# A change to a kernel

A Trainium2 kernel in raw Bass. Each change is traced through the code before it is run; then its result is given, and at the end why.

## The inputs

The reference program's inputs, by name, type and shape:

~~~text
L0_attn_u: float32 [8, 512, 256]
L0_attn_in_proj_w: float32 [1552, 256]
L0_attn_conv_w: float32 [1024, 1, 4]
L0_attn_conv_b: float32 [1024]
L0_attn_dt_bias: float32 [8]
L0_attn_A_log: float32 [8]
L0_attn_D: float32 [8]
L0_attn_fc_D_w: float32 [8, 512]
L0_attn_norm_w: float32 [512]
L0_attn_out_proj_w: float32 [256, 512]
L0_ffn_Wr: float32 [256, 8]
L0_ffn_br: float32 [8]
L0_ffn_W1: float32 [8, 256, 1024]
L0_ffn_b1: float32 [8, 1024]
L0_ffn_W2: float32 [8, 1024, 256]
L0_ffn_b2: float32 [8, 256]
L1_attn_Wq: float32 [256, 256]
L1_attn_Wk: float32 [256, 256]
L1_attn_Wv: float32 [256, 256]
L1_attn_Wo: float32 [256, 256]
L1_attn_W_down_kv: float32 [256, 64]
L1_attn_W_up_k: float32 [64, 256]
L1_attn_W_up_v: float32 [64, 256]
L1_ffn_router_w: float32 [8, 256]
L1_ffn_router_b: float32 [8]
L1_ffn_experts_inter: float32 [7, 256, 1024]
L1_ffn_experts_out: float32 [7, 1024, 256]
~~~

## The kernel

This version passes the check below. Parts that the changes do not touch are left out, as marked.

~~~python
from contextlib import ExitStack
import concourse.bass as bass
from concourse import mybir
F32 = mybir.dt.float32
I32 = mybir.dt.int32
BF16 = mybir.dt.bfloat16
ALU = mybir.AluOpType
ACT = mybir.ActivationFunctionType
AX_X = mybir.AxisListType.X
P = 128
D = 256
KD = D // P
BATCH, SEQ = 8, 512
TOK = BATCH * SEQ
NT = TOK // P
CPB = SEQ // P
EPS = 1e-5
LEAST_NORMAL = 2.0 ** -126
NE = 8
# ... lines 20 to 23 left out
NH = 8
# ... lines 25 to 28 left out
L0_TILES = (TOK + NE * (P - 1)) // P
L0_ROWS = L0_TILES * P
L1_EXPERTS = NE - 1
CAP = TOK // NE
L1_ROWS = L1_EXPERTS * CAP
# ... lines 34 to 38 left out
class Space:
    def __init__(self, nc, name):
        self.nc, self.name = nc, name
        self.mem = ExitStack()
        self.sems = []
    def __enter__(self):
        return self
    def __exit__(self, failed, *a):
        self.mem.close()
        if failed is None:
            self.nc.clear_and_free_semaphores(self.sems)
            self.nc.all_engine_barrier()
        return False
    def sb(self, name, shape, dt=F32):
        return self.mem.enter_context(self.nc.sbuf_tensor(f"{self.name}_{name}", shape, dt))
    def psum(self, name, shape, dt=F32):
        return self.mem.enter_context(self.nc.psum_tensor(f"{self.name}_{name}", shape, dt))
    def sem(self, name):
        self.sems.append(self.nc.alloc_semaphore(name=f"{self.name}_{name}"))
        return self.sems[-1]
class Chain:
    def __init__(self, eng, sem, turn=0, per_turn=0, start=0):
        self.eng, self.sem, self.base, self.n, self.per_turn = eng, sem, turn * per_turn + start, 0, per_turn
# ... lines 62 to 64 left out
    def wait(self):
        self.eng.wait_ge(self.sem, self.base + self.n)
# ... lines 67 to 69 left out
    def end(self):
# ... lines 71 to 73 left out
class Choice:
    pass
def constants(nc, kept, C):
    C.ident = kept.enter_context(nc.sbuf_tensor("ident", [P, P], F32))
    C.before = kept.enter_context(nc.sbuf_tensor("before", [P, P], F32))
    C.after = kept.enter_context(nc.sbuf_tensor("after", [P, P], F32))
    C.ones = kept.enter_context(nc.sbuf_tensor("ones", [P, P], F32))
    C.half = kept.enter_context(nc.sbuf_tensor("minus_half", [P, NT], F32))
    with Space(nc, "const") as s, nc.Block() as block:
        filled = s.sem("filled")
        @block.gpsimd
        def _(pool):
            nc.gpsimd.memset(C.ident[:], 0.0).then_inc(filled, 1)
            nc.gpsimd.memset(C.before[:], 1.0).then_inc(filled, 1)
            nc.gpsimd.memset(C.after[:], 1.0).then_inc(filled, 1)
            nc.gpsimd.memset(C.ones[:], 1.0)
            nc.gpsimd.memset(C.half[:], -0.5)
            pool.wait_ge(filled, 3)
            nc.gpsimd.affine_select(out=C.ident[:], in_=C.ident[:], compare_op=ALU.not_equal, fill=1.0,
                                    base=0, pattern=[[-1, P]], channel_multiplier=1)
            nc.gpsimd.affine_select(out=C.before[:], in_=C.before[:], compare_op=ALU.is_gt, fill=0.0,
                                    base=0, pattern=[[1, P]], channel_multiplier=-1)
            nc.gpsimd.affine_select(out=C.after[:], in_=C.after[:], compare_op=ALU.is_gt, fill=0.0,
                                    base=0, pattern=[[-1, P]], channel_multiplier=1)
# ... lines 98 to 103 stand in the diff
        xT = s.sb("xT", [P, G, KD, SEQ])
        w = s.sb("w", [P, KD, width])
        stats = s.sb("stats", [P, G, CPB, 6])
        mean = s.sb("mean", [P, G, CPB])
# ... lines 108 to 114 left out
        x_in = [s.sem(f"x_in{g}") for g in range(G)]
        x_out = [s.sem(f"x_out{g}") for g in range(G)]
        got = s.sb("got", [P, G, CPB, D]) if merge else None
        gathered = [s.sem(f"gathered{g}") for g in range(G)]
# ... lines 119 to 123 left out
        xn_kept = [s.sem(f"xn_kept{g}") for g in range(G)]
# ... lines 125 to 129 left out
        def rows(dram, i, g):
            return dram[bass.ds((i * G + g) * SEQ, SEQ), :].rearrange("(c p) d -> p c d", p=P)
        with nc.Block() as block:
            @block.sync
            def _(sp):
                sp.dma_start(w[:], w_d.rearrange("(k p) n -> p k n", p=P)).then_inc(w_in, 16)
                for i in range(TURNS):
                    for g in range(G):
                        if i:
                            sp.wait_ge(xn_ready, ((i - 1) * G + g + 1) * CPB)
                        if i and merge:
                            sp.wait_ge(x_out[g], i * 16)
                        sp.dma_start(x[:, g], rows(x_d, i, g)).then_inc(x_in[g], 16)
                    for g in range(G):
                        if merge:
                            sp.wait_ge(merged, (i * G + g + 1) * CPB)
# ... lines 146 to 158 stand in the diff
                n_links = CPB + 5
                with dve.Fori(0, TURNS) as i:
                    c = Chain(dve, chain, i, G * n_links)
                    for g in range(G):
                        dve.wait_ge(x_in[g], (i + 1) * 16)
                        if merge:
                            dve.wait_ge(gathered[g], (i + 1) * CPB * 16)
                            for t in range(CPB):
                                at = (i * G + g) * CPB + t
                                nc.vector.scalar_tensor_tensor(
                                    out=x[:, g, t], in0=got[:, g, t],
                                    scalar=merge[3][:, bass.ds(at, 1)], in1=x[:, g, t],
                                    op0=ALU.mult, op1=ALU.add).then_inc(merged, 1)
# ... lines 172 to 176 left out
                        c.link(nc.vector.tensor_tensor(mean[:, g], even, odd, ALU.add))
                        c.link(nc.vector.tensor_tensor(diff[:, g], even, odd, ALU.subtract))
                        c.link(nc.vector.scalar_tensor_tensor(
                            out=spread[:, g], in0=stats[:, g, :, 2], scalar=D * EPS, in1=stats[:, g, :, 5],
                            op0=ALU.add, op1=ALU.add))
                        c.wait()
                        c.link(nc.vector.tensor_scalar(mean[:, g], mean[:, g], 0.5, None, ALU.mult))
                        c.link(nc.vector.scalar_tensor_tensor(
                            out=diff[:, g], in0=diff[:, g], scalar=0.25, in1=diff[:, g], op0=ALU.mult, op1=ALU.mult))
                        c.wait()
                        nc.vector.scalar_tensor_tensor(
# ... lines 188 to 194 stand in the diff
                                                    ALU.subtract, ALU.mult).then_inc(xn_ready, 1)
                    for g in range(G):
                        dve.wait_ge(logits_ready, i * G + g + 1)
                        nc.vector.tensor_copy(logits[:, bass.ds((i * G + g) * CPB, CPB), :], psL[g][:]).then_inc(logits_kept, 1)
                    c.end()
                dve.wait_ge(logits_kept, BATCH)
            @block.gpsimd
            def _(pool):
                def gather(i, g):
                    if i:
                        pool.wait_ge(merged, ((i - 1) * G + g + 1) * CPB)
                        pool.wait_ge(gathered[g], i * CPB * 16)
                    for t in range(CPB):
                        at = (i * G + g) * CPB + t
                        nc.gpsimd.indirect_dma_start(
                            out=got[:, g, t, :], out_offset=None, in_=merge[0],
                            in_offset=bass.IndirectOffsetOnAxis(ap=merge[1][:, at:at + 1], axis=0),
                            bounds_check=merge[2] - 1, oob_is_err=True).then_inc(gathered[g], 16)
# ... lines 213 to 216 left out
                if merge:
                    for g in range(G):
                        gather(0, g)
                    for i in range(TURNS):
                        for g in range(G):
                            roots(i, g)
                            if i + 1 < TURNS:
                                gather(i + 1, g)
                else:
                    with pool.Fori(0, TURNS) as i:
# ... lines 227 to 229 left out
            def _(pe):
                pe.wait_ge(w_in, 16)
                with pe.Fori(0, TURNS) as i:
                    for g in range(G):
                        pe.wait_ge(xn_ready, (i * G + g + 1) * CPB)
                        pe.wait_ge(xT_ready, i * G * KD)
                        for k in range(KD):
                            for t in range(CPB):
                                mm = nc.tensor.transpose(psT[g * KD + k][:, t * P:(t + 1) * P],
                                                         xn[:, g, t, k * P:(k + 1) * P], C.ident[:])
                            mm.then_inc(turned, 1)
                    for g in range(G):
                        pe.wait_ge(xT_ready, (i * G + g + 1) * KD)
                        pe.wait_ge(logits_kept, i * G)
                        for t in range(CPB):
                            for k in range(KD):
                                mm = nc.tensor.matmul(psL[g][:, t], xT[:, g, k, t * P:(t + 1) * P], w[:, k],
                                                      start=(k == 0), stop=(k == KD - 1))
                        mm.then_inc(logits_ready, 1)
            @block.scalar
            def _(act):
                with act.Fori(0, TURNS) as i:
                    for g in range(G):
                        act.wait_ge(xT_kept[g], i * 16)
                        act.wait_ge(logits_ready, i * G)
                        for k in range(KD):
                            act.wait_ge(turned, (i * G + g) * KD + k + 1)
                            nc.scalar.copy(xT[:, g, k], psT[g * KD + k][:]).then_inc(xT_ready, 1)
def route(nc, C, name, logits, bias_bc, xn_all, xs_d, first_layer, out):
    rows = L0_ROWS if first_layer else L1_ROWS
    picks = 1 if first_layer else 2
    per_p = rows // P * D
    ZW = per_p // 4
    with Space(nc, name) as s:
# ... lines 264 to 268 left out
        weight_i = s.sb("order_i", [P, NE], I32)
        order = s.sb("order", [P, NE])
        rowbase_i = s.sb("rowbase_i", [P, NE], I32)
        rowbase = s.sb("rowbase", [P, NE])
        tile_i = s.sb("tile_i", [P, L0_TILES], I32)
# ... lines 274 to 276 left out
        hot = [s.sb(f"hot{k}", [P, NT, NE]) for k in range(picks)]
        mask = s.sb("mask", [P, NT, NE])
        best = [s.sb(f"best{k}", [P, NT]) for k in range(picks)]
# ... lines 280 to 289 left out
        slot = s.sb("slot", [P, NT])
# ... lines 291 to 305 left out
        with nc.Block() as block:
            @block.sync
            def _(sp):
                sp.dma_start(bias[:], bias_bc).then_inc(bias_in, 16)
                sp.wait_ge(zeroed, 1)
                for q in range(4):
                    sp.dma_start(xs_flat[:, q * ZW:(q + 1) * ZW], zeros[:]).then_inc(filled[q], 16)
            @block.gpsimd
            def _(pool):
                nc.gpsimd.memset(zeros[:], 0.0).then_inc(zeroed, 1)
                nc.gpsimd.iota(weight_i[:], pattern=[[-1, NE]], base=NE, channel_multiplier=0).then_inc(counted, 1)
                nc.gpsimd.iota(rowbase_i[:], pattern=[[CAP, NE]], base=-L1_ROWS, channel_multiplier=0).then_inc(counted, 1)
                nc.gpsimd.iota(tile_i[:], pattern=[[1, L0_TILES]], base=0, channel_multiplier=0).then_inc(counted, 1)
                for q in range(4):
                    pool.wait_ge(filled[q], 16)
                for t in range(NT):
                    for k in range(picks):
                        if t == 0:
                            pool.wait_ge(placed, k + 1)
                        nc.gpsimd.indirect_dma_start(
                            out=xs_d, out_offset=bass.IndirectOffsetOnAxis(ap=out.slot[k][:, t:t + 1], axis=0),
                            in_=xn_all[:, t, :], in_offset=None,
                            bounds_check=rows - 1, oob_is_err=first_layer).then_inc(scattered, 16)
                pool.wait_ge(scattered, NT * picks * 16)
            @block.scalar
            def _(act):
                act.wait_ge(shifted, 1)
                nc.scalar.activation(prob[:], lb[:], ACT.Exp).then_inc(exped, 1)
            @block.tensor
            def _(pe):
                pe.wait_ge(chosen, 1)
                nc.tensor.matmul(ps_rank[:], C.before[:], mask[:], start=True, stop=True)
                nc.tensor.matmul(ps_tile[:], C.ones[:], mask[:], start=True, stop=True).then_inc(ranked, 1)
            @block.vector
            def _(dve):
# ... lines 341 to 370 left out
                else:
# ... lines 372 to 374 left out
                    v.tensor_tensor(mask[:], hot[0][:], hot[1][:], ALU.add).then_inc(chosen, 1)
# ... lines 376 to 415 left out
def time_steps(nc, C, logits, dt_bias_bc, a_log_bc, dt, a):
    N2 = 2 * NH
    with Space(nc, "steps") as s:
# ... lines 419 to 433 left out
        with nc.Block() as block:
            @block.sync
            def _(sp):
                sp.dma_start(bias[:], dt_bias_bc).then_inc(loaded, 16)
                sp.dma_start(neg_a[:], a_log_bc).then_inc(loaded, 16)
            @block.scalar
            def _(act):
                act.wait_ge(loaded, 32)
                nc.scalar.activation(neg_a[:], neg_a[:], ACT.Exp).then_inc(exped, 1)
                act.wait_ge(mag_ready, 1)
                nc.scalar.activation(u[:], mag[:], ACT.Exp, scale=-1.0).then_inc(exped, 1)
                act.wait_ge(w_ready, 1)
                nc.scalar.activation(lw[:], w[:], ACT.Ln).then_inc(logged, 1)
            @block.vector
            def _(dve):
# ... lines 449 to 456 left out
                v.tensor_scalar(w[:], u[:], 1.0, None, ALU.add).then_inc(w_ready, 1)
# ... lines 458 to 471 left out
def mamba(nc, C, xT_d, x_d, w, dt, a, out_d):
# ... lines 473 to 481 left out
    with Space(nc, "mamba") as s:
# ... lines 483 to 532 left out
        x_in = s.sem("x_in")
# ... lines 534 to 588 left out
        with nc.Block() as block:
            @block.sync
            def _(sp):
# ... lines 592 to 599 left out
                for i in range(BATCH):
# ... lines 601 to 603 left out
                    if i:
                        sp.wait_ge(o_ready, i * CPB)
                        sp.dma_start(out_d[(i - 1) * SEQ:i * SEQ, :].rearrange("(c p) d -> p c d", p=P), o[:]).then_inc(out_stored, 16)
                    sp.dma_start(x[:], x_d[i * SEQ:(i + 1) * SEQ, :].rearrange("(c p) d -> p c d", p=P)).then_inc(x_in, 16)
                sp.wait_ge(o_ready, BATCH * CPB)
                sp.dma_start(out_d[(BATCH - 1) * SEQ:BATCH * SEQ, :].rearrange("(c p) d -> p c d", p=P), o[:]).then_inc(out_stored, 16)
                sp.wait_ge(out_stored, BATCH * 16)
            @block.tensor
            def _(pe):
# ... lines 613 to 631 left out
                def turn(i, ahead):
# ... lines 633 to 645 left out
                    for q in range(3):
                        for d in range(2):
                            lhs = C.ones if q == 2 else tri[d] if q == 0 else tri[1 - d]
                            at = (q * 2 + d) * CPB * NH
# ... lines 650 to 823 left out
            def _(pool):
                nc.gpsimd.memset(xc[:, :, 0:1], 0.0)
                nc.gpsimd.memset(xc[:, :, XW - 1:XW], 0.0).then_inc(padded, 1)
                with pool.Fori(0, BATCH) as i:
                    def masked_a(u):
# ... lines 829 to 835 left out
                        nc.gpsimd.tensor_tensor(am[:, u % NA], tri[d][:].unsqueeze(1).to_broadcast([P, NH, P]),
                                                ab[:, d, t].unsqueeze(2).to_broadcast([P, NH, P]), ALU.mult).then_inc(am_ready, 1)
# ... lines 838 to 872 left out
            def _(dve):
# ... lines 874 to 879 left out
                with dve.Fori(0, BATCH) as i:
# ... lines 881 to 907 left out
                    v.tensor_tensor(near[:], xc[:, 0:DI // P, 0:SEQ], xc[:, 0:DI // P, 2:2 + SEQ], ALU.add).then_inc(near_ready, 1)
                    dve.wait_ge(fd_done, i + 1)
                    dve.wait_ge(xfd_ready, i * CPB)
                    v.tensor_tensor(fd[:], fd_ps, d_bc[:].unsqueeze(1).to_broadcast([P, CPB, NH]), ALU.add).then_inc(fd_ready, 1)
                    def grow(k):
                        for d in range(2):
# ... lines 914 to 922 left out
                            if k:
                                v.tensor_tensor(state[:, d, to], scaled[:, d], psO[d][:], ALU.add).then_inc(state_ready, 1)
                            else:
                                v.tensor_copy(state[:, d, to], psO[d][:]).then_inc(state_ready, 1)
                    def decays(u):
# ... lines 928 to 936 left out
                        v.tensor_tensor(L[:, u % 2], L[:, u % 2], Gm[:, d].unsqueeze(1).to_broadcast([P, NH, P]), ALU.mult).then_inc(L_ready, 1)
# ... lines 938 to 945 left out
                    def finish(t):
# ... lines 947 to 955 left out
                        v.tensor_tensor(y[:, b], psY[:], xfd[:, b], ALU.add).then_inc(y_read, 1)
# ... lines 957 to 960 left out
                        v.tensor_tensor(y[:, b], y[:, b], yo[:, 1 if t == 0 else 0], ALU.add).then_inc(summed, 1)
                        dve.wait_ge(summed, i * CPB + t + 1)
                        v.tensor_tensor(y[:, b], y[:, b], zs[:, t], ALU.mult).then_inc(gated, 1)
                    def outputs(t):
                        dve.wait_ge(bank_ready, i * USES + TAIL_AT + 2 * t + 2)
                        dve.wait_ge(rstd_ready, i * CPB + t + 1)
                        if t == 0:
                            dve.wait_ge(x_in, (i + 1) * 16)
                            dve.wait_ge(out_stored, i * 16)
                        v.scalar_tensor_tensor(out=o[:, t], in0=psA[(TAIL_AT + 1) % 2][:, 0:D], scalar=rstd[:, t:t + 1],
                                               in1=x[:, t], op0=ALU.mult, op1=ALU.add).then_inc(o_ready, 1)
# ... lines 972 to 989 left out
def one_expert_each(nc, C, w1_d, b1_bc, w2_d, b2_bc, tile_expert, xs_d, ys_d):
# ... lines 991 to 994 left out
    with Space(nc, "ffn0") as s:
# ... lines 996 to 1027 left out
        with nc.Block() as block:
            @block.sync
            def _(sp):
                sp.dma_start(w1[:].rearrange("p (e k n) -> p e k n", e=NE, k=KD),
                             w1_d.rearrange("e (k p) n -> p e k n", p=P)).then_inc(w1_in[0], 16)
                sp.dma_start(w2[:].rearrange("p (e k n) -> p e k n", e=NE, k=FT),
                             w2_d.rearrange("e (k p) n -> p e k n", p=P)).then_inc(w1_in[1], 16)
                sp.dma_start(b1[:], b1_bc).then_inc(bias_in, 16)
                sp.dma_start(b2[:], b2_bc).then_inc(bias_in, 16)
                for j in range(N + LAG):
                    if j < N:
                        if j >= 2:
                            sp.wait_ge(x_turned, j - 1)
                        sp.dma_start(xs[:, j % 2], xs_d[j * P:(j + 1) * P, :]).then_inc(xs_in[j % 2], 16)
                    done = j - LAG
                    if done >= 0:
                        sp.wait_ge(y_ready, done + 1)
                        sp.dma_start(ys_d[done * P:(done + 1) * P, :], y[:, done % 2]).then_inc(y_stored[done % 2], 16)
                sp.wait_ge(y_stored[0], (N + 1) // 2 * 16)
                sp.wait_ge(y_stored[1], N // 2 * 16)
            @block.tensor
            def _(pe):
# ... lines 1050 to 1055 left out
                def up(j, b):
                    at = nc.tensor.value_load(tile_expert[0:1, bass.ds(j, 1)], min_val=0, max_val=NE - 1)
# ... lines 1058 to 1060 left out
                    for hf in range(2):
                        for k in range(KD):
                            mm = nc.tensor.matmul(psH[2 * b + hf][:], xT[:, b, k],
                                                  w1[:, bass.ds(at * W1N + (k * DFF + hf * HALF), HALF)],
# ... lines 1065 to 1073 left out
                def down(j, b):
                    at = nc.tensor.value_load(tile_expert[0:1, bass.ds(j, 1)], min_val=0, max_val=NE - 1)
                    pe.wait_ge(hT_ready, j * 2 + 2)
                    pe.wait_ge(y_ready, j)
                    for f in range(FT):
                        mm = nc.tensor.matmul(psY[:], hT[:, b, f], w2[:, bass.ds(at * W2N + f * D, D)],
# ... lines 1080 to 1098 left out
            def _(act):
                def x_out(j, b):
                    act.wait_ge(x_turned, j + 1)
                    if not isinstance(j, int) or j >= 2:
                        act.wait_ge(up_done, (j - 1) * 2)
                    nc.scalar.copy(xT[:, b], psX[:]).then_inc(xT_ready, 1)
                def relu(j, b):
                    if not isinstance(j, int) or j >= 2:
                        act.wait_ge(down_done, j - 1)
                    for hf in range(2):
                        act.wait_ge(h_turned, j * 2 + hf + 1)
                        nc.scalar.activation(hT[:, b, 4 * hf:4 * hf + 4], psT[hf][:], ACT.Relu).then_inc(hT_ready, 1)
                x_out(0, 0)
                x_out(1, 1)
                relu(0, 0)
                def step(j, b):
                    x_out(j + 1, 1 - b)
                    relu(j, b)
                pairs(act, 1, N - 1, step)
                relu(N - 1, (N - 1) % 2)
            @block.vector
            def _(dve):
                v = nc.vector
                def hidden(j, b):
                    at = v.value_load(tile_expert[0:1, bass.ds(j, 1)], min_val=0, max_val=NE - 1)
                    if not isinstance(j, int) or j >= 2:
                        dve.wait_ge(h_turned, (j - 1) * 2)
                    for hf in range(2):
                        dve.wait_ge(up_done, j * 2 + hf + 1)
                        v.tensor_tensor(h[:, b, hf * HALF:(hf + 1) * HALF], psH[2 * b + hf][:],
                                        b1[:, bass.ds(at * DFF + hf * HALF, HALF)], ALU.add).then_inc(h_ready, 1)
                def result(j, b):
                    at = v.value_load(tile_expert[0:1, bass.ds(j, 1)], min_val=0, max_val=NE - 1)
# ... lines 1132 to 1134 left out
                    v.tensor_tensor(y[:, b], psY[:], b2[:, bass.ds(at * D, D)], ALU.add).then_inc(y_ready, 1)
                dve.wait_ge(bias_in, 32)
                hidden(0, 0)
                hidden(1, 1)
                def step(j, b):
                    hidden(j + 1, 1 - b)
                    result(j - 1, 1 - b)
# ... lines 1142 to 1169 stand in the diff
        w1 = s.sb("w1", [P, 2, KD, DFF])
        w2 = s.sb("w2", [P, 2, FT, D])
        xs = s.sb("xs", [P, 2, RT, D])
        xT = s.sb("xT", [P, 2, KD, CAP])
# ... lines 1174 to 1188 left out
        def all_experts(eng, step):
            with eng.Fori(0, N // 2) as i:
# ... lines 1191 to 1193 left out
        with nc.Block() as block:
            @block.sync
            def _(sp):
                for e in range(N):
                    b = e % 2
                    if e >= 2:
                        sp.wait_ge(down_done, (e - 1) * RT)
                    sp.dma_start(xs[:, b], xs_d[e * CAP:(e + 1) * CAP, :].rearrange("(t p) d -> p t d", p=P)).then_inc(xs_in[b], 16)
                    sp.dma_start(w1[:, b], w1_d[e].rearrange("(k p) n -> p k n", p=P)).then_inc(w_in[b], 16)
                    sp.dma_start(w2[:, b], w2_d[e].rearrange("(k p) n -> p k n", p=P)).then_inc(w_in[b], 16)
# ... lines 1204 to 1230 left out
            def _(act):
                def step(e, b):
                    for k in range(KD):
                        act.wait_ge(x_turned, e * KD + k + 1)
                        act.wait_ge(up_done, e * FT)
                        nc.scalar.copy(xT[:, b, k], psX[k][:]).then_inc(xT_ready, 1)
                    for f in range(FT):
                        act.wait_ge(up_done, e * FT + f + 1)
                        act.wait_ge(down_done, e * RT)
                        nc.scalar.activation(hT[:, f], psH[f % 4][:], ACT.Relu).then_inc(hT_ready, 1)
                all_experts(act, step)
            @block.vector
            def _(dve):
                def step(e, b):
                    for t in range(RT):
                        dve.wait_ge(down_done, e * RT + t + 1)
                        if t == 0:
                            dve.wait_ge(y_stored, e * 16)
                        nc.vector.tensor_copy(y[:, t], psY[t % 2][:]).then_inc(y_ready, 1)
                all_experts(dve, step)
            @block.gpsimd
            def _(pool):
                for e in range(N):
                    pool.wait_ge(y_ready, (e + 1) * RT)
                    pool.dma_start(ys_d[e * CAP:(e + 1) * CAP, :].rearrange("(t p) d -> p t d", p=P), y[:]).then_inc(y_stored, 16)
                pool.wait_ge(y_stored, N * 16)
PAIRS = [(0, 0), (0, 1), (1, 0), (1, 1), (0, 2), (2, 0), (1, 2), (2, 1)]
def project(nc, C, xT_d, w, qp_d, kp_d, v_all):
    with Space(nc, "proj") as s:
# ... lines 1260 to 1289 left out
        stored = [[s.sem(f"stored{j}{b}") for b in range(2)] for j in range(2)]
# ... lines 1291 to 1297 left out
        with nc.Block() as block:
            @block.sync
            def _(sp):
# ... lines 1301 to 1309 left out
                for b in range(BATCH + 1):
                    for j, dst, of in ((0, qp_d, b), (1, kp_d, b - 1)):
                        if 0 <= of < BATCH:
                            sp.wait_ge(low[j], of + 1)
                            sp.dma_start(dst[of].rearrange("a (m p) t -> p (a m) t", p=P),
                                         parts[:, j, of % 2].rearrange("p a m t -> p (a m) t")).then_inc(stored[j][of % 2], 16)
# ... lines 1316 to 1319 left out
                for j in range(2):
                    for slot in range(2):
                        sp.wait_ge(stored[j][slot], BATCH // 2 * 16)
            @block.tensor
            def _(pe):
                pe.wait_ge(w_in, 6 * 16)
                def step(b, slot, new, old):
                    if new:
# ... lines 1328 to 1335 left out
                        for m in range(KD):
                            for n, ww in enumerate((wk, wv)):
# ... lines 1338 to 1360 left out
            def _(act):
                def take_high(j, b, slot):
                    act.wait_ge(taken[j], b + 1)
                    act.wait_ge(stored[j][slot], (b - slot) * 8)
# ... lines 1365 to 1368 left out
                def keep_v(b, g):
                    act.wait_ge(v_done, b * 2 + g + 1)
                    nc.scalar.copy(v_all[:, bass.ds(b * CPB + 2 * g, 2), :], psV[:]).then_inc(v_ready, 1)
# ... lines 1372 to 1417 left out
            def _(pool):
                def take_low(j, b, slot):
                    pool.wait_ge(mid[j], b + 1)
                    nc.gpsimd.tensor_tensor(parts[:, j, slot, 2], rest[:, j, slot], parts[:, j, slot, 1], ALU.subtract).then_inc(low[j], 1)
                def step(b, slot, new, old):
                    if new:
                        take_low(0, b, slot)
# ... lines 1425 to 1431 stand in the diff
    SCORE, CLIP, FADE, EXP, MIX = 13, 12, 10, 5, -2
# ... lines 1433 to 1438 stand in the diff
        dist_i = s.sb("dist_i", [P, CPB, SEQ], I32)
        dist = s.sb("dist", [P, CPB, SEQ])
        qs = s.sb("qs", [P, 2, AH, SEQ], BF16)
# ... lines 1442 to 1447 left out
        total = s.sb("total", [P, 2, CPB])
        inv = s.sb("inv", [P, 2, CPB])
        pT = s.sb("pT", [P, NPT, CPB, P])
# ... lines 1451 to 1456 stand in the diff
        psO = [s.psum(f"psO{j}", [P, CPB, HW]) for j in range(2)]
        psE = s.psum("psE", [P, SEQ])
        wo_in = s.sem("wo_in")
        counted = s.sem("counted")
        chain0 = s.sem("chain0")
        dist_ready = s.sem("dist_ready")
# ... lines 1463 to 1468 stand in the diff
        shift_ready = s.sem("shift_ready")
        exped = s.sem("exped")
        turned = s.sem("turned")
        pT_ready = s.sem("pT_ready")
        mixed = s.sem("mixed")
# ... lines 1474 to 1484 left out
        with nc.Block() as block:
            @block.sync
            def _(sp):
                sp.dma_start(wo[:], wo_d.rearrange("(k p) n -> p k n", p=P)).then_inc(wo_in, 16)
                for b in range(BATCH + 1):
                    if b < BATCH:
                        if b >= 2:
                            sp.wait_ge(scored, (b - 1) * AH * CPB)
                        for j, (qa, kb) in enumerate(PAIRS):
                            for dst, src, part in ((qs, qp_d, qa), (ks, kp_d, kb)):
                                sp.dma_start(dst[HW * j:HW * (j + 1), b % 2],
                                             src[b, part].rearrange("(h e) t -> e h t", e=HW)).then_inc(stacked[b % 2], 16)
                    if b:
# ... lines 1498 to 1509 stand in the diff
                    g, t = u // CPB, u % CPB
                    if u >= 3:
                        pe.wait_ge(clip_done, n * U + u - 2)
# ... lines 1513 to 1516 left out
                    nc.tensor.matmul(psS[BANK[u]][:], qs[:, slot, bass.ds(hp * 2 + g, 1), t * P:(t + 1) * P].rearrange("p a t -> p (a t)"),
                                     ks[:, slot, bass.ds(hp * 2 + g, 1), :].rearrange("p a t -> p (a t)"),
# ... lines 1519 to 1526 left out
                def mix(n, b, hp, u):
# ... lines 1528 to 1531 left out
                    for q in range(CPB):
                        mm = nc.tensor.matmul(psO[g][:, t], pT[:, u % NPT, q],
                                              v_all[:, bass.ds(b * CPB + q, 1), bass.ds((hp * 2 + g) * HW, HW)].rearrange("p a e -> p (a e)"),
                                              start=(q == 0), stop=(q == CPB - 1))
                    mm.then_inc(mixed, 1)
# ... lines 1537 to 1543 left out
                def project_out(b, t):
                    pe.wait_ge(hT_ready, (b + 1) * KD)
                    pe.wait_ge(out_ready, b * CPB + t)
                    for k in range(KD):
                        mm = nc.tensor.matmul(psE[:, 0:D], hT[:, k, t * P:(t + 1) * P], wo[:, k],
                                              start=(k == 0), stop=(k == KD - 1))
                    mm.then_inc(out_done, 1)
                def pair(b, slot, hp, extra=lambda u: None):
                    n = b * TURNS + hp
                    for u in range(U):
# ... lines 1554 to 1556 left out
                        elif isinstance(hp, int) and hp == 0:
                            if not first(n):
                                mix(n - 1, b - 1, TURNS - 1, u + MIX + U)
                        else:
                            mix(n - 1, b, hp - 1, u + MIX + U)
                        far, at = divmod(u + SCORE, U)
                        if not over(n + far):
                            if isinstance(hp, int) and hp + far >= TURNS:
                                score(n + far, b + 1, 1 - slot, hp + far - TURNS, at)
                            else:
                                score(n + far, b, slot, hp + far, at)
                        extra(u)
                def batch(b, slot):
# ... lines 1570 to 1581 left out
                    with pe.Fori(2, TURNS - 2) as hp:
                        pair(b, slot, hp)
                    pair(b, slot, TURNS - 2)
                    pair(b, slot, TURNS - 1)
# ... lines 1586 to 1589 left out
                with pe.Fori(0, BATCH // 2 - 1) as i:
# ... lines 1591 to 1593 left out
                for u in range(U + MIX, U):
                    mix(PAIRS_ALL - 1, BATCH - 1, TURNS - 1, u)
# ... lines 1596 to 1600 left out
            def _(act):
# ... lines 1602 to 1611 left out
                def copy(n, u):
                    act.wait_ge(turned, n * U + u + 1)
                    if not first(n) or u >= NPT:
                        act.wait_ge(mixed, n * U + u + 1 - NPT)
# ... lines 1616 to 1620 left out
                def pair(n, b=None):
                    for u in range(U):
                        far, at = divmod(u + EXP, U)
                        if not over(n + far):
                            exp(n + far, at)
# ... lines 1626 to 1633 left out
                with act.Fori(1, BATCH) as b:
                    with act.Fori(0, TURNS - 1) as hp:
                        pair((b - 1) * TURNS + 1 + hp)
                    pair(b * TURNS, b - 1)
                with act.Fori(0, TURNS - 2) as hp:
                    pair((BATCH - 1) * TURNS + 1 + hp)
# ... lines 1640 to 1643 left out
            def _(dve):
# ... lines 1645 to 1668 left out
                def normalise_heads(n, b, hp, g):
                    dve.wait_ge(inv_ready, n * 2 + g + 1)
                    dve.wait_ge(mixed, n * U + (g + 1) * CPB)
                    if isinstance(hp, int) and hp == 0 and g == 0:
                        dve.wait_ge(h_turned, b * KD)
                    v.tensor_tensor(heads[:, :, bass.ds((hp * 2 + g) * HW, HW)], psO[g][:],
# ... lines 1675 to 1681 stand in the diff
                def pair(b, hp, results=False):
                    n = b * TURNS + hp
                    for u in range(U):
                        far_f, at_f = divmod(u + FADE, U)
                        far_c, at_c = divmod(u + CLIP, U)
                        far_s, at_s = divmod(u + FADE - 1, U)
                        if u == 3 and not first(n):
                            normalise_heads(n - 1, b, TURNS - 1 if isinstance(hp, int) and hp == 0 else hp - 1, 1)
# ... lines 1690 to 1721 left out
                with dve.Fori(2, TURNS) as hp:
                    pair(0, hp)
                with dve.Fori(1, BATCH - 1) as b:
                    pair(b, 0)
                    pair(b, 1, results=True)
                    with dve.Fori(2, TURNS) as hp:
# ... lines 1728 to 1730 left out
                with dve.Fori(2, TURNS - 2) as hp:
                    pair(BATCH - 1, hp)
                pair(BATCH - 1, TURNS - 2)
                pair(BATCH - 1, TURNS - 1)
# ... lines 1735 to 1782 stand in the diff
    N2 = 2 * NH
    with ExitStack() as kept:
        def keep(where, name, shape, dt=F32):
            return where.enter_context(nc.sbuf_tensor(name, shape, dt))
        C = Constants()
        constants(nc, kept, C)
        choice0 = Choice()
        choice0.slot = [keep(kept, "slot0", [P, NT], I32)]
        choice0.gate = keep(kept, "gate0", [P, NT])
        choice0.tile_expert = keep(kept, "tile_expert", [P, L0_TILES], I32)
        with ExitStack() as mem:
            dt, step_a = keep(mem, "dt", [P, NT, N2]), keep(mem, "step_a", [P, NT, N2])
            with ExitStack() as mem0:
                logits = keep(mem0, "logits0", [P, NT, NE + N2])
                xn_all = keep(mem0, "xn_all0", [P, NT, D])
                normalise(nc, C, "norm0", a["u"], a["router_dt"], NE + N2, logits, xn_all, xnT0_d)
                route(nc, C, "route0", logits, a["br_bc"], xn_all, xs0_d, True, choice0)
# ... lines 1800 to 1822 stand in the diff
    from concourse.bass_utils import run_bass_kernel_spmd
    g = {n: np.asarray(x) for n, x in inputs.items()}
    def rows(x):
        return np.ascontiguousarray(np.broadcast_to(x.reshape(1, -1), (P, x.size)))
# ... lines 1827 to 1829 left out
    arrays = {
        "u": g["L0_attn_u"].reshape(TOK, D),
        "router_dt": np.ascontiguousarray(np.concatenate([g["L0_ffn_Wr"], in_T[:, DI + CONV:]], axis=1)),
# ... lines 1833 to 1838 left out
        "d_bc": rows(g["L0_attn_D"]),
        "d_col": column(np.repeat(g["L0_attn_D"], HD)),
        "dt_bias_bc": rows(np.concatenate([g["L0_attn_dt_bias"]] * 2)),
        "a_log_bc": rows(np.concatenate([g["L0_attn_A_log"]] * 2)),
        "br_bc": rows(g["L0_ffn_br"]),
        "w1": g["L0_ffn_W1"], "b1_bc": rows(g["L0_ffn_b1"]),
        "w2": g["L0_ffn_W2"], "b2_bc": rows(g["L0_ffn_b2"]),
        "wq": g["L1_attn_Wq"], "wk": g["L1_attn_Wk"], "wv": g["L1_attn_Wv"], "wo": g["L1_attn_Wo"],
        "wd": g["L1_attn_W_down_kv"], "wuk": g["L1_attn_W_up_k"], "wuv": g["L1_attn_W_up_v"],
        "router1": np.ascontiguousarray(g["L1_ffn_router_w"].T),
        "br1_bc": rows(g["L1_ffn_router_b"]),
        "inter": g["L1_ffn_experts_inter"], "outer": g["L1_ffn_experts_out"],
# ... lines 1851 to 1854 left out
    out_d = nc.dram_tensor("out", (TOK, D), F32, kind="ExternalOutput").ap()
    build(nc, a, out_d)
    done = run_bass_kernel_spmd(nc, [{f"in_{n}": x for n, x in arrays.items()}], core_ids=[0])
    return done.results[0]["out"].reshape(BATCH, SEQ, D)
~~~

## The check

Each version is built for the chip and then run in the instruction-level simulator with its race detector on. The run must end, and the outputs must be finite and agree with the reference within bounds. A version can fail by a data race, a semaphore race, a deadlock, NaN or inf, wrong values, a read of memory that it has not written, or a refusal by the build. The simulator fills memory that was never written with NaN and refuses most reads of bytes that still belong to an earlier tile.

## Change 1, to the kernel above

~~~diff
--- before.py
+++ after.py
@@ -98,6 +98,7 @@
 def normalise(nc, C, name, x_d, w_d, width, logits, xn_all, xT_d, merge=None):
     G = 2
     TURNS = BATCH // G
+    KEEPS = 2 if merge else 1
     with Space(nc, name) as s:
         x = s.sb("x", [P, G, CPB, D])
         xn = s.sb("xn", [P, G, CPB, D])
@@ -146,13 +147,15 @@
                             sp.dma_start(rows(merge[4], i, g), x[:, g]).then_inc(x_out[g], 16)
                         sp.wait_ge(xn_ready, (i * G + g + 1) * CPB)
                         sp.dma_start(xn_all[:, bass.ds((i * G + g) * CPB, CPB), :], xn[:, g]).then_inc(xn_kept[g], 16)
+                        if merge:
+                            sp.dma_start(rows(merge[5], i, g), xn[:, g]).then_inc(xn_kept[g], 16)
                         sp.wait_ge(xT_ready, (i * G + g + 1) * KD)
                         sp.dma_start(xT_d[:, bass.ds((i * G + g) * SEQ, SEQ)].rearrange("(k p) t -> p k t", p=P),
                                      xT[:, g]).then_inc(xT_kept[g], 16)
                 for g in range(G):
                     if merge:
                         sp.wait_ge(x_out[g], TURNS * 16)
-                    sp.wait_ge(xn_kept[g], TURNS * 16)
+                    sp.wait_ge(xn_kept[g], TURNS * KEEPS * 16)
                     sp.wait_ge(xT_kept[g], TURNS * 16)
             @block.vector
             def _(dve):
@@ -188,7 +191,7 @@
                             out=var[:, g], in0=spread[:, g], scalar=1.0 / D, in1=diff[:, g],
                             op0=ALU.mult, op1=ALU.add).then_inc(var_ready, 1)
                         dve.wait_ge(rstd_ready, i * G + g + 1)
-                        dve.wait_ge(xn_kept[g], i * 16)
+                        dve.wait_ge(xn_kept[g], i * KEEPS * 16)
                         dve.wait_ge(turned, i * G * KD)
                         for t in range(CPB):
                             nc.vector.tensor_scalar(xn[:, g, t], x[:, g, t], mean[:, g, t:t + 1], rstd[:, g, t:t + 1],
@@ -1142,28 +1145,6 @@
                 pairs(dve, 1, N - 1, step)
                 result(N - 2, N % 2)
                 result(N - 1, (N - 1) % 2)
-def gather(nc, name, rows_d, slots, n_rows, got):
-    picks = len(slots)
-    with Space(nc, name) as s:
-        cleared = s.sem("cleared")
-        gathered = s.sem("gathered")
-        with nc.Block() as block:
-            @block.gpsimd
-            def _(pool):
-                if picks > 1:
-                    pool.wait_ge(cleared, picks)
-                for t in range(NT):
-                    for k in range(picks):
-                        nc.gpsimd.indirect_dma_start(
-                            out=got[k][:, t, :], out_offset=None, in_=rows_d,
-                            in_offset=bass.IndirectOffsetOnAxis(ap=slots[k][:, t:t + 1], axis=0),
-                            bounds_check=n_rows - 1, oob_is_err=(picks == 1)).then_inc(gathered, 16)
-                pool.wait_ge(gathered, NT * picks * 16)
-            @block.vector
-            def _(dve):
-                if picks > 1:
-                    for k in range(picks):
-                        nc.vector.memset(got[k][:], 0.0).then_inc(cleared, 1)
 def full_experts(nc, C, w1_d, w2_d, xs_d, ys_d):
     RT = CAP // P
     with Space(nc, "ffn1") as s:
@@ -1425,7 +1406,7 @@
                     if old:
                         take_low(1, b - 1, 1 - slot)
                 steps(pool, step)
-def attend(nc, C, qp_d, kp_d, v_all, wo_d, res_d, out_d):
+def attend(nc, C, qp_d, kp_d, v_all, wo_d, x_d, xn_d, ys_d, choice, out_d):
     U = 2 * CPB
     TURNS = AH // 2
     PAIRS_ALL = BATCH * TURNS
@@ -1433,6 +1414,7 @@
     BANK = [0, 1, 2, 0, 1, 2, 0, 1]
     NPT = 4
     NCL = 4
+    TERMS = 3
     with Space(nc, "att") as s:
         wo = s.sb("wo", [P, KD, D])
         decay = s.sb("decay", [P, CPB, SEQ])
@@ -1451,6 +1433,8 @@
         heads = s.sb("heads", [P, CPB, D])
         hT = s.sb("hT", [P, KD, SEQ])
         res = s.sb("res", [P, CPB, D])
+        xn = s.sb("xn", [P, CPB, D])
+        got = s.sb("got", [P, 2, CPB, D])
         out = s.sb("out", [P, CPB, D])
         psS = [s.psum(f"psS{j}", [P, SEQ]) for j in range(3)]
         psT = [s.psum(f"psT{j}", [P, CPB, P]) for j in range(2)]
@@ -1463,6 +1447,10 @@
         decay_ready = s.sem("decay_ready")
         stacked = [s.sem(f"stacked{j}") for j in range(2)]
         res_in = s.sem("res_in")
+        xn_in = s.sem("xn_in")
+        cleared = s.sem("cleared")
+        gathered = s.sem("gathered")
+        added = s.sem("added")
         scored = s.sem("scored")
         clip_done = s.sem("clip_done")
         decayed = s.sem("decayed")
@@ -1498,12 +1486,38 @@
                         sp.wait_ge(out_ready, b * CPB)
                         sp.dma_start(out_d[(b - 1) * SEQ:b * SEQ, :].rearrange("(c p) d -> p c d", p=P), out[:]).then_inc(out_stored, 16)
                     if b < BATCH:
-                        sp.dma_start(res[:], res_d[b * SEQ:(b + 1) * SEQ, :].rearrange("(c p) d -> p c d", p=P)).then_inc(res_in, 16)
+                        if b:
+                            sp.wait_ge(added, b * TERMS * CPB)
+                        sp.dma_start(res[:], x_d[b * SEQ:(b + 1) * SEQ, :].rearrange("(c p) d -> p c d", p=P)).then_inc(res_in, 16)
+                        sp.dma_start(xn[:], xn_d[b * SEQ:(b + 1) * SEQ, :].rearrange("(c p) d -> p c d", p=P)).then_inc(xn_in, 16)
                 sp.wait_ge(out_stored, BATCH * 16)
             @block.gpsimd
             def _(pool):
                 for t in range(CPB):
                     nc.gpsimd.iota(dist_i[:, t], pattern=[[-1, SEQ]], base=t * P, channel_multiplier=1).then_inc(counted, 1)
+                for b in range(BATCH):
+                    if b:
+                        pool.wait_ge(added, b * TERMS * CPB)
+                    nc.gpsimd.memset(got[:], 0.0).then_inc(cleared, 1)
+                    pool.wait_ge(cleared, b + 1)
+                    for k in range(2):
+                        for t in range(CPB):
+                            at = b * CPB + t
+                            nc.gpsimd.indirect_dma_start(
+                                out=got[:, k, t, :], out_offset=None, in_=ys_d,
+                                in_offset=bass.IndirectOffsetOnAxis(ap=choice.slot[k][:, at:at + 1], axis=0),
+                                bounds_check=L1_ROWS - 1, oob_is_err=False).then_inc(gathered, 16)
+                    pool.wait_ge(res_in, (b + 1) * 16)
+                    pool.wait_ge(xn_in, (b + 1) * 16)
+                    pool.wait_ge(gathered, (b + 1) * 2 * CPB * 16)
+                    for n, factor in enumerate((choice.weight[0], choice.weight[1], choice.passed)):
+                        for t in range(CPB):
+                            at = b * CPB + t
+                            if n:
+                                pool.wait_ge(added, (b * TERMS + n - 1) * CPB + t + 1)
+                            nc.gpsimd.scalar_tensor_tensor(
+                                out=res[:, t], in0=got[:, n, t] if n < 2 else xn[:, t], scalar=factor[:, at:at + 1],
+                                in1=res[:, t], op0=ALU.mult, op1=ALU.add).then_inc(added, 1)
             @block.tensor
             def _(pe):
                 def score(n, b, slot, hp, u):
@@ -1675,7 +1689,7 @@
                                     inv[:, g].unsqueeze(2).to_broadcast([P, CPB, HW]), ALU.mult).then_inc(heads_ready, 1)
                 def result(b, t):
                     if t == 0:
-                        dve.wait_ge(res_in, (b + 1) * 16)
+                        dve.wait_ge(added, (b + 1) * TERMS * CPB)
                         dve.wait_ge(out_stored, b * 16)
                     dve.wait_ge(out_done, b * CPB + t + 1)
                     v.tensor_tensor(out[:, t], psE[:, 0:D], res[:, t], ALU.add).then_inc(out_ready, 1)
@@ -1735,48 +1749,11 @@
                 normalise_heads(PAIRS_ALL - 1, BATCH - 1, TURNS - 1, 1)
                 for t in range(CPB):
                     result(BATCH - 1, t)
-def combine(nc, C, base_d, xn_all, got, weight, passed, out_d):
-    with Space(nc, "end") as s:
-        x = s.sb("x", [P, 2, CPB, D])
-        x_in = [s.sem(f"x_in{b}") for b in range(2)]
-        added = s.sem("added")
-        stored = [s.sem(f"stored{b}") for b in range(2)]
-        terms = [(got[0], weight[0]), (got[1], weight[1]), (xn_all, passed)]
-        def rows(dram, b):
-            return dram[b * SEQ:(b + 1) * SEQ, :].rearrange("(c p) d -> p c d", p=P)
-        PER = CPB * len(terms)
-        with nc.Block() as block:
-            @block.sync
-            def _(sp):
-                for b in range(BATCH + 1):
-                    if b < BATCH:
-                        if b >= 2:
-                            sp.wait_ge(stored[b % 2], (b // 2) * 16)
-                        sp.dma_start(x[:, b % 2], rows(base_d, b)).then_inc(x_in[b % 2], 16)
-                    if b:
-                        sp.wait_ge(added, b * PER)
-                        sp.dma_start(rows(out_d, b - 1), x[:, (b - 1) % 2]).then_inc(stored[(b - 1) % 2], 16)
-                for b in range(2):
-                    sp.wait_ge(stored[b], BATCH // 2 * 16)
-            @block.vector
-            def _(dve):
-                with dve.Fori(0, BATCH // 2) as i:
-                    for slot in range(2):
-                        dve.wait_ge(x_in[slot], (i + 1) * 16)
-                        for n, (rows_of, factor) in enumerate(terms):
-                            for t in range(CPB):
-                                at = (i * 2 + slot) * CPB + t
-                                if n:
-                                    dve.wait_ge(added, (i * 2 + slot) * PER + (n - 1) * CPB + t + 1)
-                                nc.vector.scalar_tensor_tensor(
-                                    out=x[:, slot, t], in0=rows_of[:, bass.ds(at, 1), :].rearrange("p a d -> p (a d)"),
-                                    scalar=factor[:, bass.ds(at, 1)], in1=x[:, slot, t],
-                                    op0=ALU.mult, op1=ALU.add).then_inc(added, 1)
 def build(nc, a, out_d):
     def dram(name, shape, dt=F32):
         return nc.dram_tensor(name, shape, dt).ap()
     xnT0_d, xnT1_d = dram("xnT0", (D, TOK)), dram("xnT1", (D, TOK))
-    mixed_d, x1_d, base_d = dram("mixed", (TOK, D)), dram("x1", (TOK, D)), dram("base", (TOK, D))
+    mixed_d, x1_d, xn1_d = dram("mixed", (TOK, D)), dram("x1", (TOK, D)), dram("xn1", (TOK, D))
     xs0_d, ys0_d = dram("xs0", (L0_ROWS, D)), dram("ys0", (L0_ROWS, D))
     xs1_d, ys1_d = dram("xs1", (L1_ROWS, D)), dram("ys1", (L1_ROWS, D))
     qp_d, kp_d = (dram(n, (BATCH, 3, D, SEQ), BF16) for n in ("q_parts", "k_parts"))
@@ -1800,23 +1777,20 @@
                 time_steps(nc, C, logits, a["dt_bias_bc"], a["a_log_bc"], dt, step_a)
             mamba(nc, C, xnT0_d, a["u"], a, dt, step_a, mixed_d)
         one_expert_each(nc, C, a["w1"], a["b1_bc"], a["w2"], a["b2_bc"], choice0.tile_expert, xs0_d, ys0_d)
+        choice1 = Choice()
+        choice1.slot = [keep(kept, f"slot1{k}", [P, NT], I32) for k in range(2)]
+        choice1.weight = [keep(kept, f"weight1{k}", [P, NT]) for k in range(2)]
+        choice1.passed = keep(kept, "passed", [P, NT])
         with ExitStack() as mem:
             logits = keep(mem, "logits1", [P, NT, NE])
             xn_all = keep(mem, "xn_all1", [P, NT, D])
-            choice1 = Choice()
-            choice1.slot = [keep(mem, f"slot1{k}", [P, NT], I32) for k in range(2)]
-            choice1.weight = [keep(mem, f"weight1{k}", [P, NT]) for k in range(2)]
-            choice1.passed = keep(mem, "passed", [P, NT])
             normalise(nc, C, "norm1", mixed_d, a["router1"], NE, logits, xn_all, xnT1_d,
-                      merge=(ys0_d, choice0.slot[0], L0_ROWS, choice0.gate, x1_d))
+                      merge=(ys0_d, choice0.slot[0], L0_ROWS, choice0.gate, x1_d, xn1_d))
             route(nc, C, "route1", logits, a["br1_bc"], xn_all, xs1_d, False, choice1)
-            full_experts(nc, C, a["inter"], a["outer"], xs1_d, ys1_d)
-            got = [keep(mem, f"got1{k}", [P, NT, D]) for k in range(2)]
-            gather(nc, "gather1", ys1_d, choice1.slot, L1_ROWS, got)
-            combine(nc, C, x1_d, xn_all, got, choice1.weight, choice1.passed, base_d)
+        full_experts(nc, C, a["inter"], a["outer"], xs1_d, ys1_d)
         v_all = keep(kept, "v_all", [P, NT, D])
         project(nc, C, xnT1_d, a, qp_d, kp_d, v_all)
-        attend(nc, C, qp_d, kp_d, v_all, a["wo"], base_d, out_d)
+        attend(nc, C, qp_d, kp_d, v_all, a["wo"], x1_d, xn1_d, ys1_d, choice1, out_d)
 def kernel(**inputs):
     import concourse.bacc as bacc
     import numpy as np
~~~

### Trace

1. Hunks in order.
- `normalise`: new `KEEPS` (2 with merge). A second SP store `rows(merge[5], i, g)` from `xn[:, g]` increments `xn_kept[g]`. The final SP wait and the DVE wait scale by `KEEPS`.
- Top-level `gather` removed.
- `attend`: new signature; `TERMS = 3`; buffers `xn` (4 KiB per partition) and `got` (8 KiB); semaphores `xn_in`, `cleared`, `gathered`, `added`.
- SP in `attend`: a wait on `added`, then loads of `res` from `x_d` and `xn` from `xn_d`.
- Pool in `attend`: per batch a memset, 8 indirect gathers and 12 `scalar_tensor_tensor`.
- DVE `result`: waits on `added` instead of `res_in`.
- `combine` removed. In `build`, `base_d` becomes `xn1_d`, the `choice1` tensors move to `kept`, and `full_experts` runs after `mem` closes.

2. `xn_kept[g]` now has two DMAs in flight on one semaphore. Can a wait pass early? Merge case, turn 0: DVE waits for 0. Both stores follow `sp.wait_ge(xn_ready, (i * G + g + 1) * CPB)`. Turn 1: DVE waits for 32, which is both stores in full. Turn 1's stores need turn 1's `xn_ready`, which comes after that wait, so no later increment can fill the count. Turn 3 waits for 96; the end waits for 128 = 4*2*16. Partial sums are never waited on. In layer 0 `KEEPS` is 1 and the old numbers stand.

3. Is `xn1_d` complete before it is read? Slices (i*2+g)*512 for i 0..3 and g 0..1 cover 4096 rows. The final 128 wait precedes the block's end and `all_engine_barrier`, and `attend` is several Spaces later. Both sides use the `(c p) d -> p c d` layout, so token c*128+p returns to partition p, chunk c.

4. Removed waits. `gather` took with it `cleared` before the gathers and the closing wait of 1024. Now `pool.wait_ge(cleared, b + 1)` follows each memset, and `gathered` is waited at (b+1)*128: 128, 256, ..., 1024. Eight gathers of 16 make 128 per batch, and the next batch's are issued only after this wait, so only the full sum counts.

5. WAR on `got`. At b=1 Pool waits `added >= 12` before the memset; batch 0 made 3*4 = 12 increments. At b=7 it is 84. All readers of `got` are done. The memset is on eight Q7 cores, and the gathers start after its completion semaphore. For dropped tokens `oob_is_err=False` leaves the zeros, as the removed function did with its own memset.

6. In-place chain on `res[:, t]`. n=0 needs no added wait: `res_in`, `xn_in` and `gathered` are all waited. For b=1, n=1, t=2 the wait is (3+0)*4+3 = 15, and increment 15 is b=1, n=0, t=2. For n=2, t=3 it is (3+1)*4+4 = 20, the instruction n=1, t=3. Each Q7 core is FIFO and an instruction completes only when all eight are done, so a count names its instruction. The accesses also stay on each core's own partitions.

7. Reload of `res` and `xn` by SP. Iteration b first has `sp.wait_ge(out_ready, b * CPB)`: at b=1, four results have read `res`. Then `added >= 12` covers Pool's reads and writes of `res` and its reads of `xn`. The two loads use separate semaphores, one DMA per batch, with counts 16, 32, ..., 128. Could a later load fill batch b's count? Load b+1 is behind `added >= (b+1)*12`, which Pool makes only after its `res_in` wait for b. No overlap.

8. DVE `result(b, t)`: `added >= (b+1)*12` means all three terms of all four chunks are in `res`. b=0 gives 12, b=7 gives 96, the total. `res` is then overwritten only after `out_ready` reaches (b+1)*4. Pool writes it next only after `res_in` of b+1, hence after that reload. This closes the cross-engine race on `res`.

9. Is there a cycle? Pool b=1 waits for `res_in` 32; SP issues that after `out_ready` 4; DVE makes this after `added` 12, from Pool b=0, which needs only SP's first loads. SP's added wait is already implied by `out_ready`, so that wait adds nothing to what holds the `stacked` loads for the next batch. Pool's iotas for `dist_i` still come first, so DVE's setup is not held behind the gathers.

10. Operands. Pool reads and writes SBUF only; no PSUM operand. `res[:, t]`, `got[:, n, t]` and `xn[:, t]` are [128, 256] fp32, and `factor[:, at:at + 1]` is a [P, 1] fp32 scalar with at = b*4+t, 0 to 31. Is this instruction allowed on GpSimd? The kernel printed only `tensor_tensor`, `affine_select`, `iota` and `memset` there. The Trainium skill's GPSIMD page calls elementwise work on it slower, not illegal, but does not name this opcode. That is an open risk without a printed fault.

11. Values. Old `combine` used the same terms in the same order: got0*weight0, got1*weight1, xn*passed, added onto x1. `choice.slot[k]` columns at = b*4+t match token tiles. The store to `xn1_d` is the same `xn` that feeds `xn_all`.

12. Lifetimes. `choice1` tensors enter `kept` before `mem` opens, so closing `mem` frees `logits1` and `xn_all1` only. `full_experts` reads `xs1_d`, filled by `route`, whose Pool waits `scattered`. `xn_all` has no printed reader after it. `route` filling `out.weight` and `out.passed` lies in left-out lines, but `combine` already read those names.

13. Space. `attend` grows by 12 KiB. Visible parts, with `v_all` 32 KiB, come to well under 208 KiB: `decay`, `dist_i`, `dist` 24, `qs` 32 (and likely as much for `ks`), `pT` 8, six D-wide buffers and `got` about 30. Six lines of allocations are left out, so the total cannot be formed. The peak of the old middle section (two 32 KiB `got1`) falls.

14. Weighing. Every ordering found closes with an exact count. The riskiest new access is Pool's in-place update of `res` against DVE's read and SP's reload, closed by `dve.wait_ge(added, (b + 1) * TERMS * CPB)` and `sp.wait_ge(out_ready, b * CPB)`. What remains is a possible build refusal, over the GpSimd opcode or unseen space. The forecast is a pass.

Verdict before the run: it passes the check (chance of passing: 77 in 100).

### Result

The version was refused by the build.

~~~text
ValueError: I-5654: Engine Pool is invalid for TensorScalarPtr instruction. Must be DVE. A scalar_tensor_tensor runs only on the Vector engine (DVE), and the compiler refuses the program. Use nc.vector.scalar_tensor_tensor
  line 1830, in kernel: build(nc, a, out_d)
  line 1793, in build: attend(nc, C, qp_d, kp_d, v_all, a["wo"], x1_d, xn1_d, ys1_d, choice1, out_d)
  line 1494, in attend: @block.gpsimd
  line 1518, in _: nc.gpsimd.scalar_tensor_tensor(
~~~

## Trying a fix

Step 10 left this fault open: `nc.gpsimd.scalar_tensor_tensor` at line 1518, added by the change, is the TensorScalarPtr that I-5654 refuses on Pool. Pool can multiply, then add, using two `tensor_tensor` calls with a completion wait between them. This keeps the merge on Pool and its twelve `added` increments per batch.

~~~diff
--- before.py
+++ after.py
@@ -1450,4 +1450,5 @@
         xn_in = s.sem("xn_in")
         cleared = s.sem("cleared")
+        weighted = s.sem("weighted")
         gathered = s.sem("gathered")
         added = s.sem("added")
@@ -1512,11 +1513,14 @@
                     pool.wait_ge(gathered, (b + 1) * 2 * CPB * 16)
                     for n, factor in enumerate((choice.weight[0], choice.weight[1], choice.passed)):
+                        term = got[:, n] if n < 2 else xn[:]
+                        nc.gpsimd.tensor_tensor(term, term,
+                                                factor[:, b * CPB:(b + 1) * CPB].unsqueeze(2).to_broadcast([P, CPB, D]),
+                                                ALU.mult).then_inc(weighted, 1)
+                        pool.wait_ge(weighted, b * TERMS + n + 1)
+                        if n:
+                            pool.wait_ge(added, (b * TERMS + n) * CPB)
                         for t in range(CPB):
-                            at = b * CPB + t
-                            if n:
-                                pool.wait_ge(added, (b * TERMS + n - 1) * CPB + t + 1)
-                            nc.gpsimd.scalar_tensor_tensor(
-                                out=res[:, t], in0=got[:, n, t] if n < 2 else xn[:, t], scalar=factor[:, at:at + 1],
-                                in1=res[:, t], op0=ALU.mult, op1=ALU.add).then_inc(added, 1)
+                            nc.gpsimd.tensor_tensor(res[:, t], res[:, t], got[:, n, t] if n < 2 else xn[:, t],
+                                                    ALU.add).then_inc(added, 1)
             @block.tensor
             def _(pe):
~~~

Pool `tensor_tensor` with a broadcast input is already used in `mamba`. Each product is waited for before its adds; `weighted` ends at 24 and `added` still at 96. The product now overwrites `got` or `xn`, but the next memset and load wait for all adds. No SBUF is added. The first build error may have hidden a race in `attend`; with its waits recounted, that risk is moderate. Chance of passing: 85 in 100.

The patched version passed the check.

The patched version passes, so the build takes both Pool `tensor_tensor` forms and no second fault shows; it was not run on a chip. The patch cures the fault, keeping the merge on Pool. It gives up the fused multiply-add and the chunk-by-chunk chain: the four adds of one term wait for all four of the term before. No run tested a chunk-by-chunk wait on Pool, and no other printed place needs mending. The try is one cure, not the only one: the message itself names `nc.vector.scalar_tensor_tensor`, and no run tested moving these lines of `attend` to the Vector engine.

## Why change 1 failed

The rule comes from the build's message: a `scalar_tensor_tensor` may be issued only on the Vector engine, whatever its operands and waits. Before the change the removed `combine` did the same arithmetic through `nc.vector.scalar_tensor_tensor`, which kept these lines legal; the change moved it to Pool.

On a chip. The build refuses this version, so no program exists and nothing reaches a chip.

The trace in hindsight. Step 10 asked the deciding question, "Is this instruction allowed on GpSimd?", but left it as "an open risk without a printed fault", and step 14 forecast a pass with it open.

The printed code pointed the other way. Every `scalar_tensor_tensor` printed from the passing kernel is issued through `nc.vector` or `v`: in `normalise`, in `outputs` of `mamba`, and in the removed `combine`. The printed Pool blocks do their elementwise arithmetic with `tensor_tensor`, so the changed line was the first of its kind on that engine in the printed code. That is evidence, not proof; the rule itself appears only in the message.

Step 10's list of what is printed on Pool also leaves out the DMA calls `indirect_dma_start` and `dma_start`, which does not affect the verdict. The counts 32 and 128 for `xn_kept`, 12 and 96 for `added`, and 128 to 1024 for `gathered` recount correctly. The patched version keeps them and passes. The waits of 15 and 20 in step 6 belong to the refused form: the patched version waits for `added` at 16 and 20 there, so its pass does not test the 15.

To carry over. When a change moves arithmetic from the Vector engine to Pool, check each moved instruction for legality on Pool. A `scalar_tensor_tensor` must stay on the Vector engine, while a Pool `tensor_tensor` with a broadcast factor is accepted.
